# A change to a kernel

A Trainium2 kernel in raw Bass. Each change is traced through the code before it is run; then its result is given, and at the end why.

## The inputs

The reference program's inputs, by name, type and shape:

~~~text
x: float32 [12500, 128]
src: int32 [212500]
dst: int32 [212500]
edge_type_9: int32 [212500]
L0_gnn_W_msg: float32 [128, 128]
L0_gnn_b_msg: float32 [128]
L0_gnn_edge_embed: float32 [9, 128]
L0_gnn_W_ih: float32 [384, 128]
L0_gnn_W_hh: float32 [384, 128]
L0_gnn_b_ih: float32 [384]
L0_gnn_b_hh: float32 [384]
L1_gnn_eps: float32 []
L1_gnn_W1: float32 [128, 128]
L1_gnn_b1: float32 [128]
L1_gnn_gamma: float32 [128]
L1_gnn_beta: float32 [128]
L1_gnn_W2: float32 [128, 128]
L1_gnn_b2: float32 [128]
~~~

## The kernel

This version passes the check below. Parts that the changes do not touch are left out, as marked.

~~~python
from contextlib import ExitStack
import concourse.bass as bass
from concourse import mybir
N, F, E, TYPES = 12500, 128, 212500, 9
P = 128
BLOCKS = -(-N // P)
NPAD = BLOCKS * P
COLS = 1664
EPAD = COLS * P
TILES = EPAD // P
TPP = TILES // P
STEPS = E // P + BLOCKS
# ... lines 13 to 17 left out
GPC = CH // G
# ... lines 19 to 28 left out
RSLOTS = 4
BODIES = CHUNKS // RSLOTS
# ... lines 31 to 33 left out
SW = SB * P
RW = 136
PIECES, HALVES = 3, 2
TROWS = HALVES * PIECES * TYPES
KEY = F
FAR = 255.0
NBK = BLOCKS + 1
PADNODE = BLOCKS * P
LNG = 7
LNW = LNG * P
LN_TURNS = BLOCKS // LNG
NBUF = 4
NHI, NLO = 13, 8
DCOLS = 8
DPIECE = P
DPIECES = COLS // DPIECE
DROWS, DW = DCOLS * NHI, DCOLS * NLO
DIG_AT = 3
NG = 2
GW = NG * P
TURNS = BLOCKS // NG
ACT_BLOCKS = 46
VG = 4
VGROUPS = (BLOCKS - ACT_BLOCKS) // VG
FIN = 7
WIDE = 4 * P
# ... lines 60 to 67 stand in the diff
SCHUNKS = [-(-(n + BLOCKS) // CH) for n in PASSES]
FIRST_C = [sum(SCHUNKS[:z]) for z in range(NPASS)]
TILES_BY = [sum(PASSES[:z + 1]) for z in range(NPASS)]
# ... lines 71 to 78 stand in the diff
SS = -(-SUMS // P)
ROWS_D = SUMS * P
def pick_phases():
    turns = TURNS // 2
    plan, at = [(0, 1, None, 0, 0), (1, turns, None, 0, 0), (turns, turns + 1, None, 0, 0)], turns + 1
    for z in range(NPASS - 1):
        a = -(-(-(-(TILES_BY[z] + BLOCKS) // CH)) // 2)
        assert at <= a
        plan.append((at, a, None, 0, 0))
        s, n, rate = FIRST_C[z], SCHUNKS[z], SUM_RATE[z]
        plan.append((a, a + 1, s, rate, rate))
        full = n // rate
        plan.append((a + 1, a + full, s + rate, rate, rate))
        at = a + full
        if n % rate:
            plan.append((at, at + 1, s + full * rate, n % rate, rate))
            at += 1
    assert at <= PAIRS
    plan.append((at, PAIRS, None, 0, 0))
    return [p for p in plan if p[1] > p[0]]
PICK_PHASES = pick_phases()
D_OWN = NPASS * DW
D_BLK = D_OWN + NPASS * NLO
D_COL = D_BLK + NPASS * DROWS
# ... lines 103 to 107 left out
for _name, _width in (("ident", P), ("ones", P), ("before", P), ("iota", P), ("iota_p", 1), ("thr", NBK), ("node", NBK),
                      ("blk", NBK), ("step", SS), ("done", SS), ("lneps", 1), ("bneps", 1), ("pad", RW),
# ... lines 110 to 112 left out
def build_gnn(nc, x, edges, dst_next, weights, bias_cols, embed, b_msg, b2, eps1, consts, out):
    f32, i32, bf16 = mybir.dt.float32, mybir.dt.int32, mybir.dt.bfloat16
    ALU, ACT, AX = mybir.AluOpType, mybir.ActivationFunctionType, mybir.AxisListType
    ds = bass.ds
    ctx = ExitStack()
    with ctx:
# ... lines 119 to 123 left out
        def S(name):
            if name not in held:
                held[name] = ctx.enter_context(nc.semaphore(name))
            return held[name]
        def wait(engine, name, value):
            if not isinstance(value, int) or value > 0:
# ... lines 130 to 132 left out
        table_d = nc.dram_tensor("msg_table", (NPAD + 1, F), f32).ap()
# ... lines 134 to 136 left out
        sumrow_d = nc.dram_tensor("sum_block_offsets", (SS * P,), i32).ap()
        loc_d = nc.dram_tensor("step_targets", (SW, P), bf16).ap()
        rows_d = nc.dram_tensor("rows_by_src", (ROWS_D, RW), f32).ap()
        x1_d = nc.dram_tensor("x_after_layer0", (NPAD, F), f32).ap()
        H = sb("H", [P, NPAD])
        Y = sb("Y", [P, NPAD + (G - 1) * P])
# ... lines 143 to 173 left out
        lastrow = rowtab[64:65, GROUPS + TGROUPS:GROUPS + TGROUPS + 2 * NPASS * BLOCKS].rearrange("p (a b) -> p a b", a=2)
        base_s = sb("base_s", [P, NPASS, NBK])
# ... lines 176 to 185 left out
        viol = H[:, 0:COLS]
        tile_lt = viol[:, 0:NBK * TPP].rearrange("p (b t) -> p b t", t=TPP)
        blktmp = Y[:, 7 * COLS:7 * COLS + 1024].bitcast(bf16)[:, 0:SB * (BLOCKS - 1)] \
            .rearrange("p (s b) -> p s b", s=SB)
        fld = [Y[:, k * SW:(k + 1) * SW] for k in range(7)]
        fldi = [v.bitcast(i32) for v in fld]
# ... lines 192 to 196 left out
        digits = ranked[:, :, :].rearrange("p a c -> p (a c)")
# ... lines 198 to 200 left out
        skeys = [stepE[:, 2 * CH * RW + k * G * P:2 * CH * RW + (k + 1) * G * P] for k in range(2)] \
            + [digits[:, 0:G * P], blk1hf.bitcast(f32)[:, 0:G * P]]
# ... lines 203 to 225 left out
        step_at, bstep_s, part_s, boff_s = small(SS), small(SS), small(SS), small(SS, i32)
# ... lines 227 to 237 left out
        mvn = small(BLOCKS * 2)
        sdn, rstdn, nbn = small(BLOCKS), small(BLOCKS), small(BLOCKS)
        fin_mv = small(2)
        lastf = small(BLOCKS)
# ... lines 242 to 246 left out
        def bank(k):
            return ps[:, k, :]
# ... lines 249 to 281 left out
        def sum_loop(engine, body):
            with engine.Fori(0, FBODIES) as j:
                for r in range(RSLOTS):
                    body(j * RSLOTS, j, r)
            for r in range(FCH - FBODIES * RSLOTS):
                body(FBODIES * RSLOTS, FBODIES, r)
# ... lines 288 to 294 left out
        def rows_used(r):
            return 16 * len(range(r, OV, 2)) if r < 2 else 0
# ... lines 297 to 313 left out
        def _(sp):
# ... lines 315 to 318 left out
            def load_x(i):
                sp.dma_start(xbuf[i % NBUF].rearrange("p (b f) -> p b f", f=F), xv[:, i * LNG:(i + 1) * LNG, :]) \
# ... lines 321 to 331 left out
            sp.dma_start(bmsgb, b_msg.rearrange("(a f) -> a f", a=1).to_broadcast([TROWS, F])).then_inc(S("w_in"), 16)
            sp.dma_start(b2b[:, :], b2.rearrange("(a f) -> a f", a=1).to_broadcast([P, F])).then_inc(S("w_in"), 16)
# ... lines 334 to 339 left out
            sp.dma_start(table_d[NPAD:NPAD + 1, :], const("pad")[0:1, 0:F]).then_inc(S("tab_pad"), 16)
# ... lines 341 to 352 left out
            for i in range(LN_TURNS):
# ... lines 354 to 358 left out
                if i == 2:
                    sp.wait_ge(S("packed_ready"), 1)
                    sp.dma_start(fldi[1][:, 0:TILES].rearrange("p (a e) -> p a e", e=P),
# ... lines 362 to 364 left out
                sp.dma_start(table_d[0:NPAD, :].rearrange("(b p) f -> p b f", p=P)[:, i * LNG:(i + 1) * LNG, :],
                             tabt[i % NBUF].rearrange("p (b f) -> p b f", f=F)).then_inc(S(f"tab_out{i % NBUF}"), 16)
            sp.wait_ge(S("loc_ready"), 1)
            sp.dma_start(loc_d.rearrange("(s p) e -> p s e", p=P),
                         fld[1].bitcast(bf16)[:, 0:SW].rearrange("p (s e) -> p s e", e=P)).then_inc(S("loc_out"), 16)
            sp.wait_ge(S("lastrow_set"), 1)
            fixed = 0
            for z in range(NPASS):
                for c in range(USED[z] // CH, SCHUNKS[z]):
                    q = max(0, USED[z] - c * CH)
                    sp.dma_start(rows_d.rearrange("(c p k) w -> c p k w", p=P, k=CH)[FIRST_C[z] + c][:, q:CH, :],
                                 const("pad").unsqueeze(1).to_broadcast([P, CH - q, RW])).then_inc(S("pads_out"), 16)
# ... lines 377 to 386 left out
            def relay(j, r):
# ... lines 388 to 390 left out
                if not isinstance(m, int) or m >= LEAD:
# ... lines 392 to 395 left out
            padded = NPASS * BLOCKS
# ... lines 397 to 416 left out
            def cell_in(i, k):
                sp.dma_start(cell_x[k].rearrange("p (b f) -> p b f", f=F), xv[:, ds(i * NG, NG), :]) \
                    .then_inc(S(f"cell_x{k}"), 16)
            def x1_out(i):
                x1v = x1_d.rearrange("(b p) f -> p b f", p=P)
                sp.wait_ge(S("x1_kept"), i + 1)
                sp.dma_start(x1v[:, ds(i * NG, NG), :], H[:, ds(i * GW, GW)].rearrange("p (b f) -> p b f", f=F)) \
# ... lines 424 to 455 left out
            loc_in(1, 1)
            def feed(j, k, sums, first, own):
                c = j * 2 + k
                if first in FIRST_C:
                    z = FIRST_C.index(first)
                    landed(z)
                    for s, h in ((first, first % 2), (first + 1, 1 - first % 2)):
                        wait(sp, "sum_done", (s - 1) * GPC)
                        srows_in(s, h)
                if not (isinstance(c, int) and c + 2 >= CHUNKS):
                    sp.wait_ge(S("pick_oh"), (c + 1) * GPC)
                    loc_in(c + 2, k)
                for s, h in sums:
                    after = [FIRST_C[z + 1] for z in range(NPASS - 1) if isinstance(s, int) and s < FIRST_C[z + 1]]
                    if not (isinstance(s, int) and s + 2 >= after[0]):
                        sp.wait_ge(S("sum_done"), (s + 1) * GPC)
                        srows_in(s + 2, h)
            pick_loop(sp, feed)
            sp.wait_ge(S("picked"), GROUPS)
            landed(NPASS - 1)
            def rows_in(c, r):
                sp.dma_start(rrows[r].rearrange("p a w -> p (a w)"), rows_v[ds(c + OV, 1), :, :].rearrange("a p w -> (a p) w")) \
                    .then_inc(S(f"rows_in{r}"), 16)
# ... lines 479 to 487 stand in the diff
            fin_in(0)
            def next_rows(j):
                for r in range(RSLOTS):
                    sp.wait_ge(S("sum_done"), ((j - 1) * RSLOTS + r + 3) * GPC + OV * GPC)
                    rows_in(j * RSLOTS + r, r)
            with sp.Fori(1, FBODIES - 1) as j:
                next_rows(j)
                fin_in(j)
            next_rows(FBODIES - 1)
            fin_in(FBODIES - 1, BLOCKS - (FBODIES - 1) * RSLOTS * XB)
            for r in range(FCH - FBODIES * RSLOTS):
                sp.wait_ge(S("sum_done"), ((FBODIES - 1) * RSLOTS + r + 3) * GPC + OV * GPC)
                rows_in(FBODIES * RSLOTS + r, r)
            for i in range(FIN):
                sp.wait_ge(S("out_ready"), -(-((i + 1) * FINW) // WIDE))
                sp.dma_start(ov[:, i * (BLOCKS // FIN):(i + 1) * (BLOCKS // FIN), :],
                             H[:, i * FINW:(i + 1) * FINW].rearrange("p (b f) -> p b f", f=F)).then_inc(S("out_done"), 16)
            sp.wait_ge(S("out_done"), FIN * 16)
        @block.gpsimd
        def _(pool):
            pool.wait_ge(S("flag_set"), 1)
            unsorted = pool.value_load(flag[0:1, 0:1], min_val=0, max_val=1)
            with pool.If(unsorted == 0):
                pool.wait_ge(S("packed_out"), 16)
            with pool.If(unsorted != 0):
                with pool.Fori(0, COLS // G) as n:
                    pool.wait_ge(S("sort_pos"), n + 1)
                    plain(pool)
                    for q in range(G):
                        pool.indirect_dma_start(
                            out=packed_d.rearrange("a (b c) -> (a b) c", c=1),
                            out_offset=bass.IndirectOffsetOnAxis(ap=possl[:, q:q + 1], axis=0),
# ... lines 520 to 524 left out
            for s in range(SB):
                pool.indirect_dma_start(out=fldi[0][:, s * P:(s + 1) * P], out_offset=None, in_=packed_d[:, :],
                                        in_offset=bass.IndirectOffsetOnAxis(ap=tile_i[:, s:s + 1], axis=0)) \
# ... lines 528 to 539 left out
            def gather(b, h):
                pool.wait_ge(S("idx_ready"), b + 1)
                for g in range(BGROUPS):
# ... lines 543 to 546 left out
                    for q in range(G):
                        pool.indirect_dma_start(out=ring[:, r * G + q, 0:F], out_offset=None, in_=table_d[:, :],
                                                in_offset=bass.IndirectOffsetOnAxis(
                                                    ap=idxslot[:, h, g * G + q:g * G + q + 1], axis=0)) \
                            .then_inc(S(f"ring_dma{r}"), 16)
                    if g == BGROUPS // 2 and not (isinstance(b, int) and b == BATCHES - 1):
# ... lines 553 to 564 left out
            def scatter(b, h):
                pool.wait_ge(S("idx_ready"), BATCHES + b + 1)
                for g in range(BGROUPS):
# ... lines 568 to 570 left out
                    for q in range(G):
                        pool.indirect_dma_start(
                            out=rows_d[:, :], out_offset=bass.IndirectOffsetOnAxis(
                                ap=idxslot[:, h, g * G + q:g * G + q + 1], axis=0),
                            in_=ring[:, r * G + q, :], in_offset=None).then_inc(S(f"ring_dma{r}"), 16)
                    if g == BGROUPS // 2 and not (isinstance(b, int) and b == BATCHES - 1):
                        place_idx(b + 1, 1 - h, posE)
            pool.wait_ge(S("pads_out"), 16 * sum(SCHUNKS[z] - USED[z] // CH for z in range(NPASS)) + NPASS * BLOCKS * 32)
# ... lines 579 to 581 left out
            def key_onehots(c0, j, r):
                k = r % 2
                pool.wait_ge(S(f"rows_in{r}"), j * 16 + 16 + rows_used(r))
                pool.wait_ge(S("sum_done"), (c0 + r + 1 + OV) * GPC)
# ... lines 586 to 591 left out
        def _(act):
# ... lines 593 to 604 left out
            def keep_hT(i):
# ... lines 606 to 608 left out
                nc.scalar.copy(H[:, a:a + 512], bank(2 * k))
                nc.scalar.copy(H[:, a + 512:a + LNW], bank(2 * k + 1)[:, 0:LNW - 512]).then_inc(S("hT_ready"), 1)
# ... lines 611 to 636 left out
            def zero_y(a, b):
                m = (b - a) // 512 * 512
                nc.scalar.copy(Y[:, a:a + m].rearrange("p (a b) -> p a b", b=512),
                               zeros_b[:, :].unsqueeze(1).to_broadcast([P, m // 512, 512]))
# ... lines 641 to 705 left out
            def norm1(b):
                return nc.scalar.activation(H[:, ds(b * P, P)], H[:, ds(b * P, P)], ACT.Relu,
# ... lines 708 to 713 left out
            def move_rows(j, r):
# ... lines 715 to 717 left out
                nc.scalar.copy(ring[:, r * G:(r + 1) * G, KEY:KEY + 1], skeyE[:, ds(m * G, G)].unsqueeze(2))
                act.wait_ge(S("picked"), last)
                nc.scalar.copy(ring[:, r * G:(r + 1) * G, 0:F],
                               bank(r % GPC).rearrange("p (q f) -> p q f", f=F)).then_inc(S("row_moved"), 1)
# ... lines 722 to 731 left out
            def key_onehots(c0, j, r):
                k = r % 2
                act.wait_ge(S(f"rows_in{r}"), j * 16 + 16 + rows_used(r))
                act.wait_ge(S("sum_done"), (c0 + r + 1 + OV) * GPC)
# ... lines 736 to 741 left out
                for g in range(GPC):
                    act.wait_ge(S("bank_free"), (c0 + r + OV) * GPC + g + 1)
# ... lines 744 to 760 left out
        def _(dve):
            vs = nc.vector
            seq = [0]
            def link(ins):
                seq[0] += 1
                ins.then_inc(S("dve_seq"), 1)
                dve.wait_ge(S("dve_seq"), seq[0])
# ... lines 768 to 789 left out
            def digit_onehots(i):
                wait(dve, "hist_ps", i - 1)
                a = i * DPIECE
                vs.tensor_tensor(hi_oh[i % 2].rearrange("p (c h) -> p c h", h=NHI),
                                 hi_b[:, a:a + DPIECE].unsqueeze(2).to_broadcast([P, DPIECE, NHI]),
                                 iota_b[:, 0:NHI].unsqueeze(1).to_broadcast([P, DPIECE, NHI]), ALU.is_equal)
                vs.tensor_tensor(lo_oh[i % 2].rearrange("p (c h) -> p c h", h=NLO),
                                 lo_b[:, a:a + DPIECE].unsqueeze(2).to_broadcast([P, DPIECE, NLO]),
                                 iota_b[:, 0:NLO].unsqueeze(1).to_broadcast([P, DPIECE, NLO]), ALU.is_equal) \
# ... lines 799 to 802 left out
            link(vs.tensor_copy(before_b[:, :], const("before")))
# ... lines 804 to 807 left out
            vs.tensor_reduce(vcol, viol, axis=AX.X, op=ALU.add).then_inc(S("viol_summed"), 1)
            link(vs.tensor_copy(tile_end, raw_dst[:, P - 1:COLS:P]))
            dve.wait_ge(S("viol_summed"), 1)
            link(vs.tensor_tensor(tile_lt, tile_end.unsqueeze(1).to_broadcast([P, NBK, TPP]),
                                  const("node").unsqueeze(2).to_broadcast([P, NBK, TPP]), ALU.is_lt))
            vs.tensor_reduce(part_d, tile_lt, axis=AX.X, op=ALU.add).then_inc(S("tiles_counted"), 1)
# ... lines 814 to 829 left out
            with dve.If(unsorted != 0):
# ... lines 831 to 846 left out
                with dve.Fori(0, COLS // G) as n:
                    vs.tensor_tensor(sort_1h, dblk[:, ds(n * G, G)].unsqueeze(1).to_broadcast([P, NBK, G]),
                                     const("blk").unsqueeze(2).to_broadcast([P, NBK, G]), ALU.is_equal).then_inc(S("sort_oh"), 1)
# ... lines 850 to 852 left out
                    vs.tensor_reduce(possl, sort_mul.rearrange("p b q -> p q b"), axis=AX.X, op=ALU.add)
# ... lines 854 to 856 left out
            def step_blocks(first, bstep, tmp):
                link(vs.tensor_tensor(tmp, const("step")[:, 0:SB].unsqueeze(2).to_broadcast([P, SB, BLOCKS - 1]),
                                      first[:, 1:BLOCKS].unsqueeze(1).to_broadcast([P, SB, BLOCKS - 1]), ALU.is_ge))
                link(vs.tensor_reduce(bstep, tmp, axis=AX.X, op=ALU.add))
            vs.memset(bank(6)[:, 0:NPASS * DW], 0.0)
# ... lines 862 to 872 left out
            link(vs.tensor_tensor(tile_cmp, part_d[:, 1:BLOCKS].unsqueeze(1).to_broadcast([P, G, BLOCKS - 1]),
                                  tile_thr.unsqueeze(2).to_broadcast([P, G, BLOCKS - 1]), ALU.is_lt))
            link(vs.tensor_reduce(tiles_at, tile_cmp, axis=AX.X, op=ALU.add))
# ... lines 876 to 899 left out
            def digit_fields():
                dve.wait_ge(S("packed_in"), 16)
                link(vs.tensor_scalar(packed, fldi[1][:, 0:TILES], 28, None, ALU.logical_shift_right))
                link(vs.tensor_copy(hi_b, packed))
                link(vs.tensor_scalar(packed, fldi[1][:, 0:TILES], 25, NLO - 1, ALU.logical_shift_right, ALU.bitwise_and))
# ... lines 905 to 916 left out
            link(vs.tensor_tensor(digits[0:DROWS, 0:NPASS * DW].rearrange("p (z w) -> p z w", w=DW),
                                  bank(6)[0:DROWS, 0:NPASS * DW].rearrange("p (z w) -> p z w", w=DW),
                                  const("diag")[0:DROWS, :].unsqueeze(1).to_broadcast([DROWS, NPASS, DW]), ALU.mult))
            nc.vector.sem_inc(S("hist_read"), 1)
            LOC, SRC, VAL = fld[4], fld[3], fld[5]
            v3 = lambda a: a.rearrange("p (s e) -> p s e", e=P)
            dve.wait_ge(S("packed_in"), 16)
            link(vs.tensor_scalar(fldi[2][:, 0:TILES], fldi[1][:, 0:TILES], 18, None, ALU.logical_shift_right))
            vs.tensor_copy(SRC[:, 0:TILES], fldi[2][:, 0:TILES]).then_inc(S("field"), 1)
            dve.wait_ge(S("field"), 1)
            dve.wait_ge(S("step_tiles_in"), SB * 16)
            own = digits[0:DROWS, D_OWN:D_OWN + NPASS * NLO].rearrange("p (z l) -> p z l", l=NLO)
            link(vs.tensor_reduce(own, digits[0:DROWS, 0:NPASS * DW].rearrange("p (z j l) -> p z l j", l=NLO, z=NPASS),
                                  axis=AX.X, op=ALU.add))
            vs.tensor_tensor(digits[0:DROWS, D_BLK:D_BLK + NPASS * DROWS].rearrange("p (z h l) -> p z h l", l=NLO, z=NPASS),
                             own.unsqueeze(2).to_broadcast([DROWS, NPASS, NHI, NLO]),
                             const("own_hi")[0:DROWS, :].unsqueeze(1).unsqueeze(3).to_broadcast([DROWS, NPASS, NHI, NLO]),
                             ALU.mult).then_inc(S("src_digits"), 1)
            dve.wait_ge(S("fields_moved"), 4)
            dve.wait_ge(S("src_col"), 1)
            vs.tensor_copy(digits[0:DROWS, D_COL:D_COL + NPASS], bank(7)[0:DROWS, 512 - NPASS:512]).then_inc(S("src_counted"), 1)
            link(vs.tensor_scalar(fldi[1], fldi[0], 4, 16383, ALU.logical_shift_right, ALU.bitwise_and))
            link(vs.tensor_tensor(v3(LOC), v3(fldi[1]), boff_f.unsqueeze(2).to_broadcast([P, SB, P]), ALU.subtract))
            link(vs.tensor_scalar(VAL, LOC, 0.0, None, ALU.is_ge))
            link(vs.scalar_tensor_tensor(out=VAL, in0=LOC, scalar=float(P), in1=VAL, op0=ALU.is_lt, op1=ALU.mult))
            link(vs.scalar_tensor_tensor(out=LOC, in0=LOC, scalar=-FAR, in1=VAL, op0=ALU.add, op1=ALU.mult))
            link(vs.tensor_scalar(LOC, LOC, FAR, None, ALU.add))
            vs.tensor_copy(lastf[:, 3:4], LOC[:, 0:1]).then_inc(S("field"), 1)
# ... lines 945 to 954 stand in the diff
                                  const("blk").unsqueeze(1).to_broadcast([P, NPASS, NBK]), ALU.add))
            for z in range(NPASS):
                m = vs.tensor_scalar(base_s[:, z, :], firsts3[:, z, :], float(FIRST_C[z] * CH), float(P), ALU.add, ALU.mult)
            m.then_inc(S("base_s"), 1)
            link(vs.tensor_scalar(fldi[3], fldi[0], 15, None, ALU.bitwise_and))
            vs.tensor_copy(VAL, fldi[3]).then_inc(S("field"), 1)
            lastv = lastrow
            for z in range(NPASS):
                last = firsts3[64:65, z, 1:NBK]
                vs.tensor_scalar(lastv[:, 0, z * BLOCKS:(z + 1) * BLOCKS], last, float(FIRST_C[z] * CH - 1), None, ALU.add)
                link(vs.tensor_scalar(lastv[:, 1, z * BLOCKS:(z + 1) * BLOCKS], last, float(FIRST_C[z] * CH - 2), 0.0,
                                      ALU.add, ALU.max))
            dve.wait_ge(S("starts_ps_s"), 1)
            low = digits[64:65, 0:2 * NPASS * BLOCKS].bitcast(i32).rearrange("p (a b) -> p a b", a=2)
            link(vs.tensor_scalar(low, lastv, CH - 1, None, ALU.bitwise_and))
            link(vs.tensor_scalar(lastv, lastv, 4, 11, ALU.logical_shift_right, ALU.logical_shift_left))
            link(vs.tensor_tensor(lastv, lastv, low, ALU.bitwise_or))
            tmp = fldi[2][:, 0:TILES]
            vs.memset(sblkE[:, TILES:TILES + G], 0.0)
            link(vs.tensor_scalar(tmp, srcI, 7, None, ALU.logical_shift_right))
            link(vs.tensor_copy(sblkE[:, 0:TILES], tmp))
            link(vs.tensor_scalar(tmp, srcI, P - 1, None, ALU.bitwise_and))
            link(vs.tensor_copy(skeyE[:, :], tmp))
            nc.vector.sem_inc(S("fields_read"), 1)
            def step_onehots(c, k):
                wait(dve, "agg_done", (c - 1) * GPC)
                vs.tensor_tensor(type_slots(k), typE[:, ds(c * CH, CH)].unsqueeze(2).unsqueeze(3).to_broadcast([P, CH, PIECES, TYPES]),
                                 iota_ps[:, 0:TYPES].unsqueeze(1).unsqueeze(1).to_broadcast([P, CH, PIECES, TYPES]),
                                 ALU.is_equal)
                vs.tensor_tensor(oh[:, k, :, :], locE[:, ds(c * CH, CH)].unsqueeze(2).to_broadcast([P, CH, P]),
                                 iota_ps.unsqueeze(1).to_broadcast([P, CH, P]), ALU.is_equal).then_inc(S("oh_ready"), 1)
            def block_onehots(n, slot):
                wait(dve, "rank_counted", n - 3)
                vs.tensor_tensor(own_blocks(slot), sblkE[:, ds(n * G, G)].unsqueeze(2).to_broadcast([P, G, NBK]),
                                 blk_ps.unsqueeze(1).to_broadcast([P, G, NBK]), ALU.is_equal).then_inc(S("blk_made"), 1)
            def block_sums(n, slot):
                dve.wait_ge(S("blk_made"), n + 1)
                vs.tensor_reduce(blks[:, slot, :], own_blocks(slot).rearrange("p q b -> p b q"), axis=AX.X, op=ALU.add) \
# ... lines 993 to 995 left out
            def group_offsets(c, row=steprow, regs=regs):
                vs.load(regs, row[0:1, ds(c * CH, CH)].rearrange("p (g q) -> p g q", q=G)[:, :, 0])
                return [dve.snap(r, min_val=0, max_val=(BLOCKS - 1) * P) for r in regs]
            def layer0(j, k, ranks=True):
                c = j * 2 + k
                offs = group_offsets(c)
                for g in range(GPC):
                    n = c * GPC + g
                    if ranks:
                        dve.wait_ge(S("rank_ps"), n + 1)
                        own_ranks = ranked[:, g % 2, :].rearrange("p (q b) -> p q b", q=G)
                        vs.tensor_tensor(own_ranks, rank_ps.unsqueeze(1).to_broadcast([P, G, NBK]), own_blocks(g), ALU.mult) \
# ... lines 1008 to 1010 left out
                        vs.tensor_reduce(posE[:, ds(n * G, G)], own_ranks, axis=AX.X, op=ALU.add)
                        block_sums(n + 1, (g + 1) % G)
                    if g == 2 and not (isinstance(c, int) and c == CHUNKS - 1):
                        step_onehots(c + 1, 1 - k)
                    if isinstance(n, int) and n == 0:
                        dve.wait_ge(S("y_zero"), 1)
                    dve.wait_ge(S("agg_done"), n + 1)
                    wait(dve, "agg_added", n)
                    yb = Y[:, ds(offs[g], 512)]
                    vs.tensor_tensor(yb, yb, bank(1 + g), ALU.add).then_inc(S("agg_added"), 1)
            dve.wait_ge(S("steprow_in"), 64)
            dve.wait_ge(S("fields_moved"), 12)
            for k in range(NBUF):
                dve.wait_ge(S(f"tab_out{k}"), len(range(k, LN_TURNS, NBUF)) * 16)
            vs.tensor_copy(iota_ps, iota_f)
            vs.memset(ring[:, :, F:RW], 0.0).then_inc(S("ring_tails"), 1)
            link(vs.tensor_copy(blk_ps, const("blk")))
            step_onehots(0, 0)
            block_onehots(0, 0)
            block_sums(0, 0)
            nc.vector.sem_inc(S("lastrow_set"), 1)
            for k in range(2):
                layer0(0, k)
            with dve.Fori(1, TCHUNKS // 2) as j:
# ... lines 1035 to 1047 stand in the diff
                pos, own = posE[:, q:TILES:G], sblkE[:, q:TILES:G]
                ta, tb = digits[:, 0:TGROUPS].bitcast(i32), blk1hf[:, 0:2 * TGROUPS].bitcast(i32)
                for a in range(q):
                    link(vs.tensor_tensor(ta, own, sblkE[:, a:TILES:G], ALU.is_equal))
                    link(vs.tensor_tensor(pos, pos, ta, ALU.add))
                vs.tensor_scalar(ta, pos, 127, 4, ALU.bitwise_and, ALU.logical_shift_left)
                link(vs.tensor_scalar(tb, pos, 7, CH - 1, ALU.logical_shift_right, ALU.bitwise_and))
                link(vs.tensor_tensor(ta, ta, tb, ALU.bitwise_or))
                link(vs.tensor_scalar(tb, pos, 11, 11, ALU.logical_shift_right, ALU.logical_shift_left))
                link(vs.tensor_tensor(pos, ta, tb, ALU.bitwise_or))
            for c in range(TCHUNKS, CHUNKS):
                layer0(c // 2, c % 2, ranks=False)
                if c - TCHUNKS < G:
                    positions(c - TCHUNKS)
                if c - TCHUNKS == G - 1:
                    nc.vector.sem_inc(S("posE_ready"), 1)
                    sum_blocks()
            def cell_turn(i, k, j=None):
                first, last = (i, i) if isinstance(i, int) else (4, TURNS - 1)
                o = 1 - k
                gate, blend, add = last < TURNS, first >= 1 and last - 1 < TURNS, first >= 2 and last - 2 < TURNS
                var, keep = first >= 3 and last - 3 < TURNS, first >= 4
                if keep:
# ... lines 1071 to 1077 left out
                if blend:
                    dve.wait_ge(S("cand"), i)
                    wait(dve, "hn_ps", i - 2)
                    vs.tensor_tensor(hnbuf[o], H[:, ds((i - 1) * GW, GW)], nbuf[o], ALU.subtract).then_inc(S("cell_h"), 1)
# ... lines 1082 to 1087 left out
                if var:
                    dve.wait_ge(S("x1_kept"), i - 2)
                    plain(dve)
                    for b in range(NG):
                        m = vs.bn_stats(stats[:, b * 6:(b + 1) * 6], H[:, ds((i - 3) * GW + b * P, P)])
                    m.then_inc(S("bn2"), 1)
                if add:
                    dve.wait_ge(S("hn_ps"), i - 1)
                    dve.wait_ge(S(f"cell_x{k}"), j * 16)
                    vs.tensor_tensor(H[:, ds((i - 2) * GW, GW)], cell_x[k], bank(4 + k)[:, 0:GW], ALU.add) \
# ... lines 1098 to 1116 left out
            def norm_scaled(i):
                v = H[:, (ACT_BLOCKS + i * VG) * P:(ACT_BLOCKS + (i + 1) * VG) * P]
# ... lines 1119 to 1123 left out
            def norm_relu(i):
                v = H[:, (ACT_BLOCKS + i * VG) * P:(ACT_BLOCKS + (i + 1) * VG) * P]
# ... lines 1126 to 1144 left out
            def sum_keys(s, k, g):
                if g == 0:
                    dve.wait_ge(S(f"rows_in{k}"), rows_turn(s, k))
                wait(dve, "sum_done", (s - 1) * GPC + g + 1)
                vs.tensor_tensor(skeys[g].rearrange("p (q e) -> p q e", e=P),
                                 srows[k][:, g * G:(g + 1) * G, KEY:KEY + 1].to_broadcast([P, G, P]),
                                 iota_f.unsqueeze(1).to_broadcast([P, G, P]), ALU.is_equal).then_inc(S("key_oh_v"), 1)
            def sum_add(s, g, offs):
                n = s * GPC + g
                dve.wait_ge(S("sum_done"), n + 1)
                wait(dve, "bank_free", n)
                yb = Y[:, ds(offs[g], 512)]
                vs.tensor_tensor(yb, yb, bank(GPC + g), ALU.add).then_inc(S("bank_free"), 1)
            def picks_and_sums(j, k, sums, first, own):
                layer1_pick(j, k)
                if own:
                    own_rows(j * 2 + k, k)
                offs = []
                for i, (s, h) in enumerate(sums):
                    offs.append(group_offsets(s, sumrow, (regs, regs_o)[i % 2]))
                    for g in range(GPC):
                        sum_keys(s, h, g)
                        if i:
                            sum_add(sums[i - 1][0], g, offs[i - 1])
                for g in range(GPC if sums else 0):
                    sum_add(sums[-1][0], g, offs[-1])
            dve.wait_ge(S("steprow_in"), 96)
            pick_loop(dve, picks_and_sums)
            def key_onehots(c0, j, r, piece):
                k = r % 2
                dve.wait_ge(S(f"rows_in{r}"), j * 16 + 16 + rows_used(r))
                dve.wait_ge(S("sum_done"), (c0 + r + 1 + OV) * GPC)
                a, b = (piece * 2 + 1 if piece else 0), piece * 2 + 3
                vs.tensor_tensor(oh[:, k, a:b, :], rrows[r][:, a:b, KEY:KEY + 1].to_broadcast([P, b - a, P]),
                                 iota_f.unsqueeze(1).to_broadcast([P, b - a, P]), ALU.is_equal).then_inc(S("key_oh_v"), 1)
# ... lines 1180 to 1186 stand in the diff
            def layer1_sum(c0, j, r):
                offs = group_offsets(c0 + r + OV, sumrow)
                for g in range(GPC):
                    n = (c0 + r + OV) * GPC + g
                    if g < V_PIECES and not (isinstance(c0, int) and c0 + r == FCH - 1):
                        if r < RSLOTS - 1:
                            key_onehots(c0, j, r + 1, g)
                        else:
                            key_onehots(c0 + RSLOTS, j + 1, 0, g)
                    dve.wait_ge(S("sum_done"), n + 1 + 2 * GPC)
                    dve.wait_ge(S("bank_free"), n + 2 * GPC)
                    yb = Y[:, ds(offs[g], 512)]
                    vs.tensor_tensor(yb, yb, bank(r % 2 * GPC + g), ALU.add).then_inc(S("bank_free"), 1)
# ... lines 1200 to 1205 stand in the diff
            for r in range(RSLOTS):
                layer1_sum(0, 0, r)
            with dve.Fori(1, FBODIES) as j:
                for r in range(RSLOTS):
                    layer1_sum(j * RSLOTS, j, r)
            for r in range(FCH - FBODIES * RSLOTS):
                layer1_sum(FBODIES * RSLOTS, FBODIES, r)
            def lin1_stats(i, k, w):
                w = w if w == WIDE else N - (WTURNS - 1) * WIDE
                dve.wait_ge(S("lin1"), i + 1)
                vs.bn_stats(fin_stats[:, ds(i * 6, 6)], Y[:, ds(i * WIDE, w)]).then_inc(S("lin1_stats"), 1)
            wide_loop(dve, lin1_stats)
            dve.wait_ge(S("lin1_stats"), WTURNS)
            link(vs.bn_aggr(fin_mv, fin_stats))
            vs.tensor_scalar(negmu, fin_mv[:, 0:1], -1.0, None, ALU.mult)
            nc.vector.sem_inc(S("fin_var"), 1)
            dve.wait_ge(S("bsd_ready"), 1)
            link(vs.reciprocal(brs, bsd))
            link(vs.tensor_tensor(scale_c, brs, bcol[:, 7:8], ALU.mult))
            vs.scalar_tensor_tensor(out=shift_c, in0=negmu, scalar=scale_c, in1=bcol[:, 8:9],
                                    op0=ALU.mult, op1=ALU.add).then_inc(S("bn_ready"), 1)
            def final(i, k, w):
                dve.wait_ge(S("lin2_ps"), i + 1)
                o = H[:, ds(i * WIDE, w)]
# ... lines 1230 to 1233 left out
        def _(pe):
# ... lines 1235 to 1241 left out
            with pe.If(unsorted != 0):
# ... lines 1243 to 1245 left out
                mm(sort_ps, ident, start_d.unsqueeze(2).to_broadcast([P, NBK, G]), start=True, stop=True)
# ... lines 1247 to 1258 left out
            def messages(i):
                pe.wait_ge(S("hT_ready"), i + 1)
                wait(pe, "tab_ready", i)
                for b in range(LNG):
                    o = mm(bank(4 + b // 4)[:, b % 4 * P:(b % 4 + 1) * P],
                           H[:, i * LNW + b * P:i * LNW + (b + 1) * P], wT[:, 0, :], start=True, stop=True)
                o.then_inc(S("m_ready"), 1)
            def digit_counts(i):
                pe.wait_ge(S("hist_oh"), i + 1)
                z = sum(i * P >= t for t in TILES_BY)
                for a in range(DPIECE // DCOLS):
                    m = mm(bank(6)[0:DROWS, z * DW:(z + 1) * DW], hi_oh[i % 2][:, a * DROWS:(a + 1) * DROWS],
                           lo_oh[i % 2][:, a * DW:(a + 1) * DW], start=False, stop=True, skip_group_check=True)
                m.then_inc(S("hist_ps"), 1)
            for i in range(LN_TURNS + 1):
                if i < LN_TURNS:
                    hT(i)
                if i == 1:
                    pe.wait_ge(S("w_in"), 176)
                    pe.wait_ge(S("step_tables"), 1)
                    nc.tensor.transpose(bank(7)[0:TABR, 0:P], tables_f[:, :], ident).then_inc(S("tables_T"), 1)
                if i >= 1:
                    messages(i - 1)
                if i >= DIG_AT:
                    digit_counts(i - DIG_AT)
            for i in range(LN_TURNS + 1 - DIG_AT, DPIECES):
                digit_counts(i)
            pe.wait_ge(S("hist_read"), 1)
            for f, (src_f, need) in enumerate(((fld[3], 1), (fld[4], 2), (fld[5], 3))):
                pe.wait_ge(S("field"), need)
# ... lines 1289 to 1295 stand in the diff
                for a in range(4):
                    if f >= 2:
                        pe.wait_ge(S("fields_moved"), (f - 2) * 4 + a + 1)
                    for s in range(a * 4, min(a * 4 + 4, SB if f else TB)):
                        o = nc.tensor.transpose(bank((f % 2) * 4 + a)[:, s % 4 * P:(s % 4 + 1) * P],
                                                src_f[:, s * P:(s + 1) * P], ident)
                    o.then_inc(S("fields_T"), 1)
                if f == 0:
                    pe.wait_ge(S("tab_ready"), LN_TURNS)
                    pe.wait_ge(S("src_digits"), 1)
                    for z in range(NPASS):
                        m = mm(bank(7)[0:DROWS, 512 - NPASS + z:512 - NPASS + z + 1],
                               digits[0:DROWS, D_BLK + z * DROWS:D_BLK + (z + 1) * DROWS], ones_f[0:DROWS, 0:1],
                               start=True, stop=True)
                    m.then_inc(S("src_col"), 1)
            regs = [pe.alloc_register(f"step_off{q}") for q in range(CH)]
            slots = [pe.alloc_register(f"step_slot{q}") for q in range(CH)]
            def step_offsets(c, row=steprow):
                nc.tensor.load(regs, row[0:1, ds(c * CH, CH)])
            def step_slots(c):
                nc.tensor.load(slots, slotrow[:, ds(c * CH, CH)])
            def wait_tiles(name, n):
                pe.wait_ge(S(name), pe.value_load(needrow[:, ds(n, 1)], min_val=1, max_val=TGROUPS))
            def rel(g, q):
                first = pe.snap(regs[g * G], min_val=0, max_val=(BLOCKS - 1) * P)
                own = pe.snap(regs[g * G + q], min_val=0, max_val=(BLOCKS - 1) * P)
                return nc.s_assert_within(pe.snap(own - first), 0, q * P,
                                          skip_runtime_bounds_check_because="consecutive steps' blocks differ by 0 or 1")
            def sum_rows(g, k, n):
                for q in range(G):
# ... lines 1326 to 1328 left out
                    mm(o, oh[:, k, s, :], ringf[:, ds(tile, F)], start=False, stop=True, skip_group_check=True)
# ... lines 1330 to 1347 left out
            def layer0(j, k, ranks=True, fresh=None):
# ... lines 1349 to 1352 left out
                for g in range(GPC):
                    n = c * GPC + g
                    count_types(g, k, n)
                    if ranks:
                        if not isinstance(n, int) or n > 0:
                            pe.wait_ge(S("rank_read"), n)
                            rank_after((g + 3) % G).then_inc(S("rank_counted"), 1)
                        if fresh is not None and g == 0:
                            mm(rank_ps, ident, base_s[:, fresh, :], start=True, stop=True)
# ... lines 1362 to 1370 left out
            pe.wait_ge(S("base_s"), 1)
            for z in range(NPASS):
                a, b = (TILES_BY[z] - PASSES[z]) // (2 * CH), TILES_BY[z] // (2 * CH)
# ... lines 1374 to 1388 left out
            def gates(i, k):
                pe.wait_ge(S("msg_moved"), i + 1)
                wait(pe, "cand_in", i - 1)
                msg, h = Y[:, ds(i * GW, GW)], H[:, ds(i * GW, GW)]
# ... lines 1393 to 1416 left out
            def h2T(c, k):
                wait(pe, "h2_done", c - 1)
                for b in range(NG):
                    m = nc.tensor.transpose(bank(4 + k)[:, b * P:(b + 1) * P], H[:, ds(c * GW + b * P, P)], ident)
                m.then_inc(S("h2_ps"), 1)
            picked_ps = ps[:, 0:GPC, :].rearrange("p a b -> p (a b)")
            def picks(j, k, own):
# ... lines 1424 to 1428 left out
                for g in range(GPC):
# ... lines 1430 to 1432 left out
                    for q in range(G):
                        off = pe.snap(regs[g * G + q], min_val=0, max_val=(BLOCKS - 1) * P)
                        slot = pe.snap(slots[g * G + q], min_val=0, max_val=(CH - 1) * P)
                        m = mm(picked_ps[:, ds(slot, P)], pick[g][:, q * P:(q + 1) * P], H[:, ds(off, P)],
                               start=False, stop=True, skip_group_check=True)
                    m.then_inc(S("picked"), 1)
            def overlapped_sum(s, h):
                step_offsets(s, sumrow)
                for g in range(GPC):
                    pe.wait_ge(S("key_oh_v"), s * GPC + g + 1)
                    wait(pe, "bank_free", (s - 1) * GPC + g + 1)
                    mm(bank(GPC + g)[:, P:], zeros_b[:, 0:P], zeros_b[:, P:], start=True, stop=True)
                    for q in range(G):
                        o = bank(GPC + g)[:, 0:P] if q == 0 else ps[:, GPC + g, ds(rel(g, q), P)]
                        m = mm(o, srows[h][:, g * G + q, 0:F], skeys[g][:, q * P:(q + 1) * P],
                               start=q == 0, stop=True, skip_group_check=True)
                    m.then_inc(S("sum_done"), 1)
            def picks_and_sums(j, k, sums, first, own):
                picks(j, k, own)
                if first == 0:
                    pe.wait_ge(S("h2_done"), TURNS)
                for s, h in sums:
                    overlapped_sum(s, h)
            pe.wait_ge(S("steprow_in"), 96)
            pe.wait_ge(S("h2_act"), ACT_BLOCKS // 2)
            pe.wait_ge(S("h2_vec"), VGROUPS)
            pick_loop(pe, picks_and_sums, TURNS // 2)
            def layer1_sum(c0, j, r):
                k = r % 2
                step_offsets(c0 + r + OV, sumrow)
                for g in range(GPC):
                    if g * G < OH_V:
                        pe.wait_ge(S("key_oh_v"), (c0 + r + 1) * V_PIECES + OV * GPC)
                    if (g + 1) * G > OH_V:
                        pe.wait_ge(S("key_oh_p"), c0 + r + 1)
                    if (g + 1) * G > OH_V + OH_P:
                        pe.wait_ge(S("key_oh_a"), c0 + r + 1)
                    pe.wait_ge(S("bank_zero"), (c0 + r) * GPC + g + 1)
                    for q in range(G):
                        s = g * G + q
                        o = bank(r % 2 * GPC + g)[:, 0:P] if q == 0 else ps[:, r % 2 * GPC + g, ds(rel(g, q), P)]
# ... lines 1474 to 1479 stand in the diff
            def lin1(i, k, w):
                wait(pe, "lin1", i - WSLOTS + 1)
                mm(bank(4 + k)[:, 0:w], wT[:, 7, :], Y[:, ds(i * WIDE, w)], start=True, stop=True).then_inc(S("lin1_ps"), 1)
            wide_loop(pe, lin1)
            def lin2(i, k, w):
                pe.wait_ge(S("z_ready"), i + 1)
                wait(pe, "out_ready", i - WSLOTS + 1)
                for b in range(w // P):
                    m = mm(bank(k)[:, b * P:(b + 1) * P], fin_z[k][:, b * P:(b + 1) * P], wT[:, 8, :], start=True, stop=True)
                m.then_inc(S("lin2_ps"), 1)
            wide_loop(pe, lin2)
def shape_constants(np):
    c = np.zeros((P, CF_W), np.float32)
    def put(name, value):
        a, w = CF[name]
        c[:, a:a + w] = value
    put("ident", np.eye(P))
    put("ones", 1.0)
    put("before", np.triu(np.ones((P, P)), 1))
    put("iota", np.arange(P))
    put("iota_p", np.arange(P)[:, None])
    put("thr", np.arange(NBK) - 0.5)
    put("node", np.arange(NBK) * P - 0.5)
    put("blk", np.arange(NBK))
    steps = np.arange(SS) * P + np.arange(P)[:, None]
    put("step", steps)
    put("done", -(BLOCKS - 1.0) * sum((steps >= FIRST_C[z] * CH) for z in range(1, NPASS)))
# ... lines 1507 to 1514 left out
def kernel(x, src, dst, edge_type_9, L0_gnn_W_msg, L0_gnn_b_msg, L0_gnn_edge_embed, L0_gnn_W_ih, L0_gnn_W_hh,
# ... lines 1516 to 1524 left out
    mats = [a(L0_gnn_W_msg)] + [w_ih[k * F:(k + 1) * F] for k in range(3)] + [w_hh[k * F:(k + 1) * F] for k in range(3)] \
        + [a(L1_gnn_W1), a(L1_gnn_W2)]
    b_ih, b_hh = a(L0_gnn_b_ih).reshape(3, F), a(L0_gnn_b_hh).reshape(3, F)
    arrays = {
        "in_x": np.concatenate([a(x), np.zeros((NPAD - N, F), np.float32)]),
        "in_edges": np.stack([edge_rows(dst, PADNODE), edge_rows(src, PADNODE), edge_rows(edge_type_9, 0)]),
        "in_dst_next": edge_rows(a(dst)[1:], PADNODE),
        "in_weights": np.ascontiguousarray(np.concatenate([m.T for m in mats], axis=1)),
        "in_bias_cols": np.ascontiguousarray(np.stack([*b_ih, *b_hh, a(L1_gnn_b1), a(L1_gnn_gamma), a(L1_gnn_beta)], axis=1)),
# ... lines 1534 to 1541 left out
    out = nc.dram_tensor("out_x", (NPAD, F), mybir.dt.float32, kind="ExternalOutput").ap()
# ... lines 1543 to 1545 left out
~~~

## The check

Each version is built for the chip and then run in the instruction-level simulator with its race detector on. The run must end, and the outputs must be finite and agree with the reference within bounds. A version can fail by a data race, a semaphore race, a deadlock, NaN or inf, wrong values, a read of memory that it has not written, or a refusal by the build. The simulator fills memory that was never written with NaN and refuses most reads of bytes that still belong to an earlier tile.

## Change 1, to the kernel above

~~~diff
--- before.py
+++ after.py
@@ -60,8 +60,8 @@
 WTURNS = -(-NPAD // WIDE)
 WSLOTS = 4
 FINW = NPAD // FIN
-PASSES = (896, 512, 256)
-SUM_RATE = (4, 6)
+PASSES = (896, 384, 256, 128)
+SUM_RATE = (6, 4, 8)
 NPASS = len(PASSES)
 PADS = EPAD - E
 USED = [n + BLOCKS for n in PASSES[:-1]] + [(PASSES[-1] * P - PADS) // P + BLOCKS]
@@ -71,8 +71,9 @@
 OV = FIRST_C[-1]
 FCH = SCHUNKS[-1]
 FBODIES = FCH // RSLOTS
-XB = 5
+XB = 10
 XLAST = (BLOCKS - (FBODIES - 1) * RSLOTS * XB) // (FCH - FBODIES * RSLOTS)
+XPIECES = 16 * -(-BLOCKS // XB)
 XPARTS = (FBODIES - 1) * RSLOTS + FCH - FBODIES * RSLOTS
 ALLC = OV + FCH
 SUMS = ALLC * CH
@@ -479,9 +480,10 @@
             x1v = x1_d.rearrange("(b p) f -> p b f", p=P)
             ov = out.rearrange("(b p) f -> p b f", p=P)
             def fin_in(i, n=RSLOTS * XB):
-                for h in range(2):
-                    sp.dma_start(H[:, ds(i * (RSLOTS * XB * F) + h * (n // 2 * F), n // 2 * F)].rearrange("p (b f) -> p b f", f=F),
-                                 x1v[:, ds(i * (RSLOTS * XB) + h * (n // 2), n // 2), :]).then_inc(S("fin_x"), 16)
+                for a in range(0, n, XB):
+                    w = min(XB, n - a)
+                    sp.dma_start(H[:, ds(i * (RSLOTS * XB * F) + a * F, w * F)].rearrange("p (b f) -> p b f", f=F),
+                                 x1v[:, ds(i * (RSLOTS * XB) + a, w), :]).then_inc(S("fin_x"), 16)
             sp.wait_ge(S("sum_done"), OV * GPC)
             for r in range(RSLOTS):
                 rows_in(r, r)
@@ -945,10 +947,10 @@
             vs.tensor_copy(fld[1].bitcast(bf16)[:, 0:SW], LOC).then_inc(S("loc_ready"), 1)
             dve.wait_ge(S("starts_ps_s"), 1)
             dve.wait_ge(S("fields_moved"), 8)
-            early = NPASS - 1
-            starts, firsts = fldi[1][:, 896:896 + NPASS * NBK], fld[1][:, 1200:1200 + NPASS * NBK]
+            early = 2
+            starts, firsts = fldi[1][:, 896:896 + NPASS * NBK], fld[1][:, 1300:1300 + NPASS * NBK]
             vs.tensor_copy(starts[:, 0:early * NBK], bank(7)[:, 256:256 + early * NBK])
-            link(vs.tensor_copy(starts[:, early * NBK:], bank(3)[:, 256:256 + NBK]))
+            link(vs.tensor_copy(starts[:, early * NBK:], bank(3)[:, 256:256 + (NPASS - early) * NBK]))
             link(vs.tensor_scalar(starts, starts, 7, None, ALU.logical_shift_right))
             firsts3 = firsts.rearrange("p (z b) -> p z b", b=NBK)
             link(vs.tensor_tensor(firsts3, starts.rearrange("p (z b) -> p z b", b=NBK),
@@ -1035,13 +1037,16 @@
                 for k in range(2):
                     layer0(j, k)
             def sum_blocks():
-                tmp = digits.bitcast(bf16)[:, 0:SS * (BLOCKS - 1)].rearrange("p (s b) -> p s b", s=SS)
+                cuts = (0, SS // 2, SS)
                 vs.tensor_scalar(step_at, const("step"), float(P), None, ALU.mult)
                 link(vs.tensor_copy(bstep_s, const("done")))
                 for z in range(NPASS):
-                    link(vs.tensor_tensor(tmp, step_at.unsqueeze(2).to_broadcast([P, SS, BLOCKS - 1]),
-                                          base_s[:, z, 1:BLOCKS].unsqueeze(1).to_broadcast([P, SS, BLOCKS - 1]), ALU.is_ge))
-                    link(vs.tensor_reduce(part_s, tmp, axis=AX.X, op=ALU.add))
+                    for a, b in zip(cuts, cuts[1:]):
+                        tmp = digits.bitcast(bf16)[:, 0:(b - a) * (BLOCKS - 1)].rearrange("p (s b) -> p s b", s=b - a)
+                        link(vs.tensor_tensor(tmp, step_at[:, a:b].unsqueeze(2).to_broadcast([P, b - a, BLOCKS - 1]),
+                                              base_s[:, z, 1:BLOCKS].unsqueeze(1).to_broadcast([P, b - a, BLOCKS - 1]),
+                                              ALU.is_ge))
+                        link(vs.tensor_reduce(part_s[:, a:b], tmp, axis=AX.X, op=ALU.add))
                     link(vs.tensor_tensor(bstep_s, bstep_s, part_s, ALU.add))
                 vs.tensor_scalar(boff_s, bstep_s, float(P), None, ALU.mult).then_inc(S("src_tables"), 1)
             def positions(q):
@@ -1180,7 +1185,7 @@
             b2_blocks = b2b[:, :].unsqueeze(1)
             def add_b2(i, r):
                 if r == 0:
-                    dve.wait_ge(S("fin_x"), i * 32 + 32)
+                    dve.wait_ge(S("fin_x"), XPIECES if isinstance(i, int) and i == FBODIES - 1 else i * 64 + 64)
                 w = XLAST if isinstance(i, int) and i == FBODIES - 1 else XB
                 v = H[:, ds(i * (RSLOTS * XB * F) + r * w * F, w * F)].rearrange("p (b f) -> p b f", f=F)
                 vs.tensor_tensor(v, v, b2_blocks.to_broadcast([P, w, F]), ALU.add).then_inc(S("b2_added"), 1)
@@ -1200,6 +1205,7 @@
                 if not (isinstance(j, int) and j == 0):
                     add_b2(j - 1, r)
             dve.wait_ge(S("picked"), GROUPS)
+            dve.wait_ge(S("sum_done"), (OV + 2) * GPC)
             nc.vector.sem_inc(S("bank_free"), 2 * GPC)
             for piece in range(V_PIECES):
                 key_onehots(0, 0, 0, piece)
@@ -1289,7 +1295,7 @@
                 if f == 1:
                     pe.wait_ge(S("src_counted"), 1)
                     for z in range(NPASS):
-                        o = bank(7)[:, 256 + z * NBK:256 + (z + 1) * NBK] if z < NPASS - 1 else bank(3)[:, 256:256 + NBK]
+                        o = bank(7 if z < 2 else 3)[:, 256 + z % 2 * NBK:256 + (z % 2 + 1) * NBK]
                         m = mm(o, digits[0:DROWS, D_COL + z:D_COL + z + 1].to_broadcast([DROWS, P]),
                                const("before")[0:DROWS, 0:NBK], start=True, stop=True)
                     m.then_inc(S("starts_ps_s"), 1)
@@ -1474,6 +1480,7 @@
                         m = mm(o, rrows[r][:, s, 0:F], oh[:, k, s, :], start=False, stop=True, skip_group_check=True)
                     m.then_inc(S("sum_done"), 1)
             pe.wait_ge(S("bank_clear"), TGROUPS + GPC)
+            pe.wait_ge(S("bank_free"), OV * GPC)
             nc.tensor.sem_inc(S("sum_done"), 2 * GPC)
             sum_loop(pe, layer1_sum)
             pe.wait_ge(S("bank_free"), (ALLC + 2) * GPC)
~~~

### Trace

1. Hunks, in order.
 - PASSES gains a fourth pass and SUM_RATE a third rate. This changes SCHUNKS, FIRST_C, OV, FCH, SS and the digits offsets.
 - XB goes 5 to 10, and XPIECES is new.
 - fin_in loads H in pieces of XB blocks on `fin_x`.
 - starts grows and firsts moves inside fld[1]; two passes are read from bank 7 and two from bank 3.
 - sum_blocks splits `tmp` (digits, bf16) into two cuts.
 - add_b2 gets new `fin_x` wait values.
 - DVE waits `sum_done` before raising `bank_free`.
 - PE places starts in banks 7 and 3.
 - PE waits `bank_free` before raising `sum_done`.

2. Numbers. BLOCKS=98, NBK=99, TILES=1664; the shift by 4 and the 512-wide groups give CH=16, G=4, GPC=4. SCHUNKS = 63, 31, 23, 15; FIRST_C = 0, 63, 94, 117; OV=117, FCH=15, FBODIES=3. SUMS=2112, SS=17 (was 16). XLAST=(98-80)/3=6, XPARTS=2*4+3=11, XPIECES=160. Passes stay multiples of 128, so `z = sum(i * P >= t ...)` splits digit pieces cleanly: 7, 3, 2, 1 of 13. The halves of `// (2 * CH)` are whole: 28, 40, 48, 52.

3. Do the phases fit `assert at <= PAIRS`? PAIRS is left out; STEPS=1758 gives 110 chunks, so 55 pairs. That agrees with the old plan, which also ends at 55. New plan: z=0 starts at 32, 63 at rate 6: 32, 33..42, remainder 3 at 42, ending 43. z=1: ceil(87/2)=44, 31 at rate 4: 44, 45..51, remainder 3 at 51, ending 52. z=2: ceil(103/2)=52, 23 at rate 8: 52, 53, remainder 7 at 54, ending 55. Both asserts hold, with nothing to spare.

4. Row prefetch in feed. Could a loop phase, where s is not an int, load past its pass? The last looped s are 59 and 90 (the third pass's phases are one pair each); s+2 is 61 and 92, inside passes ending at 62 and 93. In the remainders, 60 loads 62, and 61 is stopped by `s + 2 >= after[0]` with after[0]=63. At pair 52, chunk 94 waits sum_done for chunks 0..92 and chunk 95 for 0..93, which frees slots 0 and 1. Each of 117 chunks is loaded once. OV is now odd: `rows_used` gives 59*16 and 58*16, the even and odd counts, provided slots follow parity as the two `first % 2` loads do. The sums' slot rule is in left-out lines.

5. digits capacity. `ranked[:, g % 2, :]` holds q=G by NBK, so two halves make 792 f32 columns. D_OWN=256, D_BLK=288, D_COL=704, end 708. `low` takes 2*4*98=784. Both fit. `low` covers D_COL on partition 64, but DVE waits `starts_ps_s` first, and those matmuls are the readers. sum_blocks at one cut would need 17*97=1649 bf16 of 1584; the two cuts need 776 and 873, so the split is needed and fits. Reuse of `tmp` between cuts goes through `link`, and part_s[:, 0:8] and [:, 8:17] are both written before the add. The reduction writes f32 counts of at most 97.

6. starts and firsts. starts spans 896..1292, firsts 1300..1696, inside SW=14*128=1792. The bf16 target copy occupies f32 columns 0..896, so the `loc_out` DMA does not meet them.

7. PSUM. Passes 0,1 use bank 7 columns 256..454, below src_col at 508..512. Passes 2,3 use bank 3 columns 256..454. Transposes fill at most 256 columns of bank 3 or 7 (s=12,13). Could PE write bank 3 while ACT still empties f=0? PE waits `src_counted`, which DVE raises after `fields_moved` 4. Could the f=2 transposes hit bank 3 while DVE reads the new 198 columns? They need `field` 3, raised by the VAL copy issued after the linked starts copies. Bank 7 under f=1 is protected by `fields_moved` 8. The collision rule the Trainium skill states for PSUM, bank by quadrant, is met by these waits. Each group is one start=True matmul on disjoint columns, so cleared bits cost nothing.

8. lastrow grows to 784 columns from 856, ending at 1640; the width of rowtab, like the sizes of sumrow and the SBUF total, is left out. The growth is a few KiB at most and no sum can be formed.

9. fin_in. fin_in(0): 4 DMAs, 64. `Fori(1, 2)`: one trip, 64. fin_in(2, 18): a=0 w=10, a=10 w=8, 32. The total is 160 = XPIECES. add_b2 waits 64, 128, then 160 for i=2, where `i == FBODIES - 1` holds because j=3 is an int. Blocks are 0..39, 40..79, 80..97 in 10,10,10,10 twice, then 6,6,6. All 98 are covered.

10. Can the wait for 64 be met by fin_in(1) while a fin_in(0) piece is missing? The Trainium skill warns that DMAs sharing one semaphore can fill each other's count. fin_in(1) is issued only after chunk 3 is summed, while DVE waits at chunk 4. No wait on `fin_x` by itself forces fin_in(0) to land first. The distance is four chunks of PE work, against about 2.6 MB (about 7 us at HBM rate). I leave this as a doubt, neither created nor widened in kind by four pieces. The waits for 128 and 160 have similar distances; 160 is the full total and is unambiguous.

11. The two new waits. PE needs `bank_free` OV*GPC=468, all of which come from DVE's sum_add in pick_loop, before DVE's own new wait. DVE then needs sum_done 119*4=476: 468 matmul groups plus PE's 8. PE reaches that increment without needing DVE's later `bank_free` 8, unless `bank_clear` does; its increments are left out, but TGROUPS+GPC reads as clears tied to picked groups. DVE's first `key_onehots` already needed (OV+1)*GPC, so PE's increment had to precede DVE's progress there anyway. No cycle is visible. The waits also order each bulk increment after every earlier increment of its counterpart.

12. Last chunks: next_rows(2) waits through chunk 7; the tail r=0..2 loads chunks 12..14 after chunks 8..10. DVE's final skip is `c0 + r == FCH - 1` = 14. ACT, Pool and PE use the same FBODIES.

13. Pads. USED = 994, 482, 354, 222; pad DMAs number 1+1+1+2, and the Pool formula gives the same. The last pass needs at most about 226 of 240 steps. Largest encoded row: (2111>>4)<<11 = 268288, plus at most 2047, below ROWS_D=270336, exact in f32.

14. Weighing. No certain fault appears. The riskiest new access is PE/DVE use of bank 3 columns 256..454, closed by `src_counted` and by `field` 3 coming after the starts copies. What remains is the unseen buffer widths and the shared `fin_x` count. The forecast is a pass.

Verdict before the run: it passes the check (chance of passing: 77 in 100).

### Result

The version passed the check. It also gave the right result on a Trainium2 chip.

## Why change 1 passed

A near version failed with a semaphore race:

~~~text
SemaphoreRace: PE (I-53608) increments semaphore 152:sum_done from 468 to 476 and is not ordered after DVE (I-12616)'s wait for it >= 465, which can be met by PE (I-53477) (incremented it to 465) and also by this update: on hardware the wait may pass after either.
~~~

From that version to this one:

~~~diff
--- before.py
+++ after.py
@@ -1206,4 +1206,5 @@
                     add_b2(j - 1, r)
             dve.wait_ge(S("picked"), GROUPS)
+            dve.wait_ge(S("sum_done"), (OV + 2) * GPC)
             nc.vector.sem_inc(S("bank_free"), 2 * GPC)
             for piece in range(V_PIECES):
@@ -1480,4 +1481,5 @@
                     m.then_inc(S("sum_done"), 1)
             pe.wait_ge(S("bank_clear"), TGROUPS + GPC)
+            pe.wait_ge(S("bank_free"), OV * GPC)
             nc.tensor.sem_inc(S("sum_done"), 2 * GPC)
             sum_loop(pe, layer1_sum)
~~~

The easiest place to break is the handover between the overlapped sums and the last pass, where each engine raises a shared semaphore by 8 with a bare increment.

In the near version PE ran `nc.tensor.sem_inc(S("sum_done"), 2 * GPC)`, 468 to 476, straight after `bank_clear`. DVE's `sum_add` could still stand at `dve.wait_ge(S("sum_done"), n + 1)` for chunk 116 (464 + 1 = 465). PE's own waits in `overlapped_sum` reach only `bank_free` (116-1)*4+4 = 464, so they order nothing after the waits for 465 to 468. The message names exactly this pair. The rule, from the message, is that an increment able to meet a wait that an earlier increment is meant to meet must be ordered after that wait or after the increments that the wait counts.

`pe.wait_ge(S("bank_free"), OV * GPC)` needs 468, which DVE reaches only after its last `sum_add` wait. That new wait could itself be met by DVE's `sem_inc(S("bank_free"), 2 * GPC)`. `dve.wait_ge(S("sum_done"), (OV + 2) * GPC)`, 476, puts that increment after PE's, hence after PE's wait. The version with only one of the two lines was not run.

The kernel before the change has neither line, and its plan also ends at pair 55. No printed line shows what protected it; `bank_clear`'s increments are left out.

The trace in hindsight. Step 11 decided it: it traced both new waits, found 468 and 476, no cycle, and the order of the bulk increments. It did not name the fault that they prevent, a bulk increment able to meet DVE's waits for 465 to 468, and step 14 called bank 3 the riskiest access.

Steps 3 (`PAIRS`), 4 (slot rule), 8 (buffer widths) and 11 ("reads as clears tied to picked groups") rested on left-out lines or a guess.

The passing build settles the `PAIRS` assert and the space doubts. The simulator raised no race over the shared `fin_x` count of step 10; the right result on the chip does not prove that order on every schedule.

To carry over. When an engine raises a semaphore by a bare increment at a handover between phases, check that the increment is ordered after every other engine's wait that is meant for an earlier increment but that it could also meet, or after the increments that such a wait counts, the last group's waits included, and check any added wait against the mirror increment.
